# A change to a kernel

A Trainium2 kernel in raw Bass. Each change is traced through the code before it is run; then its result is given, and at the end why.

## The inputs

From the reference program:

~~~python
kernel_name = 'mk_xattn_ffn_d1_seqx_r8_2e5a33'
~~~

The reference program's inputs, by name, type and shape:

~~~text
x: float32 [32, 128, 128]
ctx_1024: float32 [32, 128, 128]
_lenS2: int32 [32]
L0_xattn_Wq: float32 [128, 128]
L0_xattn_Wk: float32 [128, 128]
L0_xattn_Wv: float32 [128, 128]
L0_xattn_Wo: float32 [128, 128]
L0_ffn_centroids: float32 [8, 128]
L0_ffn_gamma: float32 [8, 128]
L0_ffn_beta: float32 [8, 128]
L0_ffn_W1: float32 [8, 512, 128]
L0_ffn_b1: float32 [8, 512]
L0_ffn_W2: float32 [8, 128, 512]
L0_ffn_b2: float32 [8, 128]
~~~

## The kernel

This version passes the check below. Parts that the changes do not touch are left out, as marked.

~~~python
import struct
from contextlib import ExitStack
import concourse.bass as bass
from concourse import mybir
F32 = mybir.dt.float32
BF16 = mybir.dt.bfloat16
I32 = mybir.dt.int32
ALU = mybir.AluOpType
ACT = mybir.ActivationFunctionType
AX = mybir.AxisListType
def xattn_ffn_kernel(nc, x_dram, ctx_dram, lens_dram, wq_dram, wk_dram, wv_dram, wo_dram,
                     cent_dram, gamma_dram, beta_dram, w1_dram, b1_dram, w2_dram, b2_dram, out_dram):
    B, S, D = x_dram.shape
    P = 128
    H, DH = 16, D // 16
    CB = 4
    NCH = B // CB
    TOK = CB * S
    SG = 4
    SLOTS = CB * (H // SG)
    NPAIR = H // 2
    NT = 6
    HROWS = NT * DH
    SROWS = 2 * HROWS
    MROWS = SROWS + 3
    VW = 32
    QSCALE = float(DH) ** -0.5
    EPS = 1e-5
    ONE_ONE = struct.unpack("<f", struct.pack("<I", 0x3F803F80))[0]
    E, F, _ = w1_dram.shape
    FC = F // P
    T = B * S
    ROOM = T + P
    UN = 8
    NTILE = -(-(T // P + E - 1) // UN) * UN
    PW = 2 * D + 4
    GATE, TOKEN = 2 * D, 2 * D + 1
    NOWHERE = 1 << 20
    XT, QQ, CT, KK, VV, FT = 0, 1, 4, 6, 9, 12
    E_FIRST = 2
    PREPARE = (1, 3, 5, 8, 10, 12)
    SIDES = (range(FC // 2), range(FC // 2, FC))
    XN_AT = {6: (0, 1), 8: (2,), 10: (3,)}
    Z_AT = {12: (0,), 14: (1, 2), 15: (3,)}
    NPL = 7
    POS = SLOTS
    STEPS = NCH + 4
    assert S == P and D == P and DH == 8
    es = ExitStack()
    with es:
        def sb(name, shape, dt=F32):
            return es.enter_context(nc.sbuf_tensor(name, shape, dt))
        def psum(name, shape, dt=F32):
            return es.enter_context(nc.psum_tensor(name, shape, dt))
        def sem(name):
            return es.enter_context(nc.semaphore(name))
        q_scr = nc.dram_tensor("q_scr", (P, NT, TOK), BF16, kind="Internal").ap()
        k_scr = nc.dram_tensor("k_scr", (P, NT, TOK), BF16, kind="Internal").ap()
        m_scr = nc.dram_tensor("m_scr", (96, S), BF16, kind="Internal").ap()
        routed = nc.dram_tensor("routed", (E * ROOM + P, PW), F32, kind="Internal").ap()
        x_all = sb("x_all", [P, B, D])
# ... lines 62 to 67 left out
        q_parts = sb("q_parts", [P, 3, TOK], BF16)
        k_parts = sb("k_parts", [P, 3, TOK], BF16)
# ... lines 70 to 94 left out
        neg_half = sb("neg_half", [P, B])
# ... lines 96 to 113 left out
        centT = sb("centT", [P, E])
        f_stats = sb("f_stats", [P, CB, 6])
        f_mv = sb("f_mv", [P, CB, 2])
        f_neg_mean = sb("f_neg_mean", [P, CB])
        f_bias = sb("f_bias", [P, CB])
        f_vare = sb("f_vare", [P, CB])
        f_rstd = sb("f_rstd", [P, CB])
        f_rz = sb("f_rz", [P, CB])
        p_tmp = sb("p_tmp", [P, CB])
        eps_t = sb("eps_t", [P, CB])
        feats = sb("feats", [P, CB, D])
        featsT = sb("featsT", [P, TOK])
        rows = [sb(f"rows{i}", [P, CB, PW]) for i in range(2)]
# ... lines 127 to 133 left out
        before = sb("before", [P, E], BF16)
# ... lines 135 to 153 left out
        tile_expert = sb("tile_expert", [P, NTILE], I32)
# ... lines 155 to 171 left out
        names = ("weights_in ident_done x_in x_first lens_in ctx_in_s wt_done wt_copied const_done mask_done "
# ... lines 173 to 176 left out
                 "wo_done x1_done out_done0 out_done1 out_done2 out_done3 stack_init0 stack_init1 ones_init v_init pool_turn sp_turn "
                 "vec_in b2_in w_in0 w_in1 w_in2 w_in3 w1t_done w2t_done w1raw_ready w2T_ready beta_done w1T_ready b1_ready "
                 "route_init stat_step stats_ready route_vars pl_step feats_ready z_ready residual_ready best_ready choice_step here_ready before_ready rank_read fT_done fT_ready score_done "
                 "gate_exp place_step place_ready onehot_ready rank_done row_ready score_read vec_turn token_next scattered vec_turned vecT_ready "
                 "count_done table_step pad_ready padded0 padded1 table_ready tile_in0 tile_in1 tile_in2 tile_in3 tile_in4 tile_in5 tile_in6 tile_in7 "
                 "zt_done zT_ready up_done0 up_done1 w1_here w2_here hidT_ready0 hidT_ready1 down_done ysum_ready y_ready").split()
        s = {n: sem(n) for n in names}
        block = es.enter_context(nc.Block())
        CREDIT = 2
        PV_CREDIT = 4
        def load_expert(engine, e):
            engine.dma_start(w1_stage[e % 4][:, :, :], w1_dram[e].rearrange("(c f) d -> f c d", f=P)).then_inc(s[f"w_in{e % 4}"], 16)
            engine.dma_start(w2_stage[e % 4][:, :], w2_dram[e]).then_inc(s[f"w_in{e % 4}"], 16)
        def pad(engine, i):
            engine.wait_ge(s["pad_ready"], 1)
            for e in range(i * E // 2, (i + 1) * E // 2):
                row = engine.value_load(pad_place[0:1, e:e + 1], min_val=0, max_val=E * ROOM - P)
                engine.dma_start(routed[bass.ds(row, P), :], empty[:, :]).then_inc(s[f"padded{i}"], 16)
        @block.sync
        def _(sp):
            sp.dma_start(x_all[:, 0:CB, :], x_dram[0:CB].rearrange("b t d -> t b d")).then_inc(s["x_first"], 16)
            sp.dma_start(lens_i[:, :], lens_dram.rearrange("(o b) -> o b", o=1).broadcast_to([P, B])).then_inc(s["lens_in"], 16)
            sp.dma_start(x_all[:, CB:2 * CB, :], x_dram[CB:2 * CB].rearrange("b t d -> t b d")).then_inc(s["x_first"], 16)
            for i, w in enumerate((wq_dram, wk_dram, wv_dram, wo_dram)):
                sp.dma_start(w_raw[:, i, :], w).then_inc(s["weights_in"], 16)
            def load_ctx(c):
                src = ctx_dram[bass.ds(CB * c, CB)]
                sp.dma_start(ctx_in[:, :, :], src.rearrange("b t d -> t b d")).then_inc(s["ctx_in_s"], 16)
                sp.dma_start(ctx_first[:, :, :], src[:, 0:1, :].rearrange("b o d -> o b d").broadcast_to([P, CB, D])).then_inc(s["ctx_in_s"], 16)
            load_ctx(0)
            with nc.allow_non_contiguous_dma(reason="8 x 128 values"):
# ... lines 208 to 211 left out
            for c in range(2, NCH, 2):
                sp.dma_start(x_all[:, CB * c:CB * (c + 2), :], x_dram[CB * c:CB * (c + 2)].rearrange("b t d -> t b d")).then_inc(s["x_in"], 16)
            for e in range(E_FIRST):
                load_expert(sp, e)
            def load_stack(r, half, columns):
                q_rows = q_scr.rearrange("(s i d) c t -> i (d c) s t", i=2, d=DH)
                for i in range(2):
                    sp.dma_start(q_stack[r][HROWS * i:HROWS * (i + 1), :, i, columns], q_rows[i][:, :, columns]).then_inc(s["stack_in"], 16)
                sp.dma_start(k_stack[r][0:SROWS, :, columns], k_scr.rearrange("(s i) c t -> (i c) s t", i=16)[:, :, columns]).then_inc(s["stack_in"], 16)
            def step(t, r):
                k = 2 * t + r
                known = isinstance(t, int)
                if not known or 1 <= k <= NCH:
                    if not known or k >= 3:
                        sp.wait_ge(s["st_done"], SLOTS * (k - 2))
                    sp.wait_ge(s["stack_in"], 96 * (k - 1) + 48)
                    sp.sem_inc(s["sp_turn"])
                    load_stack((r + 1) % 2, 1, slice(TOK // 2, TOK))
                if not known or k < NCH - 1:
                    sp.wait_ge(s["cT_done"], k + 1)
                    sp.sem_inc(s["sp_turn"])
                    load_ctx(k + 1)
                if not known or k < NCH:
                    if not (known and k == 0):
                        sp.wait_ge(s["stack_in"], 96 * k)
                    for ready, scr, (lo, hi), parts, (first, end) in (("q_hi", q_scr, (0, 3), q_parts, (0, 1)),
                                                                     ("q_mid", q_scr, (3, 5), q_parts, (1, 2)),
                                                                     ("q_lo", q_scr, (5, 6), q_parts, (2, 3)),
                                                                     ("k_hi", k_scr, (5, 6), k_parts, (0, 1)),
                                                                     ("k_mid", k_scr, (3, 5), k_parts, (0, 2)),
                                                                     ("k_lo", k_scr, (0, 3), k_parts, (0, 3))):
                        sp.wait_ge(s[ready], k + 1)
                        part = parts[:, first:end, :]
                        if hi - lo > end - first:
                            part = part.broadcast_to([P, hi - lo, TOK])
                        sp.dma_start(scr[:, lo:hi, :], part).then_inc(s["scr_written"], 16)
                    sp.wait_ge(s["scr_written"], 96 * (k + 1))
                    if not known or k >= 2:
                        sp.wait_ge(s["st_done"], SLOTS * (k - 2) + SLOTS // 2)
                    if known and k < 2:
                        sp.wait_ge(s[f"stack_init{r}"], 1)
                    sp.sem_inc(s["sp_turn"])
                    load_stack(r, 0, slice(0, TOK // 2))
            step(0, 0)
            for e in range(E_FIRST, 4):
                load_expert(sp, e)
            sp.dma_start(b2_row[:, :, :], b2_dram.rearrange("(o e) d -> o e d", o=1).broadcast_to([P, E, D])).then_inc(s["b2_in"], 16)
            step(0, 1)
            step(1, 0)
# ... lines 261 to 267 left out
            pad(sp, 0)
            sp.wait_ge(s["scattered"], 16 * (B + 1))
            for i in range(2):
                sp.wait_ge(s[f"padded{i}"], 16 * E // 2)
            sp.wait_ge(s["table_ready"], 1)
            def load_tile(t, q):
                i = UN * t + q
                if not (isinstance(t, int) and t == 0):
                    sp.wait_ge(s["y_ready"], i - UN + 1)
                    sp.sem_inc(s["sp_turn"])
                    sp.wait_ge(s[f"out_done{q % 4}"], 16 * (2 * t + q // 4 - 1))
                    sp.sem_inc(s["sp_turn"])
                row = sp.value_load(tile_row[0:1, bass.ds(i, 1)], min_val=0, max_val=E * ROOM)
                sp.dma_start(tile_in[q], routed[bass.ds(row, P), :]).then_inc(s[f"tile_in{q}"], 16)
# ... lines 282 to 289 left out
        def _(pool):
            def stack_constants(i):
                pool.memset(q_stack[i][:, :, :, :].rearrange("p a b t -> p (a b t)").bitcast(F32), 0.0).then_inc(s[f"stack_init{i}"], 1)
            def deviations(i, bs):
                pool.wait_ge(s["vare_ready"], i + 1)
                pool.tensor_tensor(rstd[:, bs], x_vare[:, bs], neg_half[:, bs], ALU.pow).then_inc(s["ln_pow"], 1)
# ... lines 296 to 308 left out
            def constants():
                pool.memset(v_blk[1][:, :, :, :], 0.0).then_inc(s["v_init"], 1)
                stack_constants(1)
                deviations(1, slice(2 * CB, B))
                pool.memset(empty[:, :], 0.0).then_inc(s["pool_turn"], 1)
                pool.memset(eps_t[:, :], EPS)
                pool.memset(ones16[:, :], 1.0)
                pool.memset(ones_e[:, :], 1.0)
                pool.memset(before[:, :], 0.0)
                for i in range(2):
                    pool.memset(rows[i][:, :, TOKEN + 1:PW], 0.0)
                pool.memset(upto[:, :], 1.0).then_inc(s["route_init"], 1)
                pool.wait_ge(s["route_init"], 1)
                pool.memset(empty[:, TOKEN:TOKEN + 1].bitcast(I32), NOWHERE).then_inc(s["route_init"], 1)
                pool.affine_select(out=upto[:, :], in_=upto[:, :], compare_op=ALU.is_gt, fill=0.0, base=0,
                                   pattern=[[1, P]], channel_multiplier=-1)
                pool.iota(expert_id[:, :], pattern=[[1, E]], base=0, channel_multiplier=0, allow_small_or_imprecise_dtypes=True)
                pool.iota(expert_base[:, :], pattern=[[ROOM, E]], base=0, channel_multiplier=0, allow_small_or_imprecise_dtypes=True)
                pool.iota(tile_bound[:, :], pattern=[[P, T // P]], base=0, channel_multiplier=0, allow_small_or_imprecise_dtypes=True)
                pool.iota(tile_id[:, :], pattern=[[1, NTILE]], base=0, channel_multiplier=0, allow_small_or_imprecise_dtypes=True)
                pool.iota(token_f[:, :], pattern=[[S, CB]], base=0, channel_multiplier=1,
                          allow_small_or_imprecise_dtypes=True).then_inc(s["route_init"], 1)
                pool.wait_ge(s["route_init"], 3)
                pool.dma_start(routed[E * ROOM:E * ROOM + P, :], empty[:, :]).then_inc(s["scattered"], 16)
            def route_vars(c):
                steps = ((f_rstd, f_vare[:, :], neg_half[:, 0:CB], ALU.pow), (p_tmp, f_rstd[:, :], f_rstd[:, :], ALU.mult),
                         (p_tmp, p_tmp[:, :], f_mv[:, :, 1], ALU.mult), (p_tmp, p_tmp[:, :], eps_t[:, :], ALU.add),
                         (p_tmp, p_tmp[:, :], neg_half[:, 0:CB], ALU.pow), (f_rz, p_tmp[:, :], f_rstd[:, :], ALU.mult),
                         (f_bias, f_rz[:, :], f_neg_mean[:, :], ALU.mult))
                pool.wait_ge(s["route_vars"], c + 1)
                if not (isinstance(c, int) and c == 0):
                    pool.wait_ge(s["z_ready"], CB * c)
                for i, (out, a, b, op) in enumerate(steps):
                    if i:
                        pool.wait_ge(s["pl_step"], NPL * c + i)
                    pool.tensor_tensor(out[:, :], a, b, op).then_inc(s["pl_step"], 1)
                assert NPL == len(steps)
            def residual(c, buf):
                if not (isinstance(c, int) and c == 0):
                    pool.wait_ge(s["scattered"], 16 + 16 * CB * (c - 1))
                pool.wait_ge(s["feats_ready"], c + 1)
                pool.tensor_tensor(rows[buf][:, :, D:2 * D], feats[:, :, :], x_all[:, bass.ds(CB * c, CB), :], ALU.add).then_inc(s["residual_ready"], 1)
            def scatter(c, buf):
                pool.wait_ge(s["residual_ready"], c + 1)
                pool.wait_ge(s["z_ready"], CB * (c + 1))
                pool.wait_ge(s["place_ready"], c + 1)
                pool.sem_inc(s["pool_turn"])
                for b in range(CB):
                    pool.indirect_dma_start(out=routed, out_offset=bass.IndirectOffsetOnAxis(ap=place[buf][:, b:b + 1], axis=0),
                                            in_=rows[buf][:, b, :], in_offset=None).then_inc(s["scattered"], 16)
            def low_part(k, parts, rest, ready, lo):
                pool.wait_ge(s[ready], k + 1)
                pool.tensor_tensor(parts[:, 2, :], rest[:, :], parts[:, 1, :], ALU.subtract).then_inc(s[lo], 1)
            def keep_columns(c, buf):
                if isinstance(c, int) and c == 0:
                    pool.wait_ge(s["v_init"], 2)
                if not (isinstance(c, int) and c < 2):
                    pool.wait_ge(s["pv_done"], PV_CREDIT + SLOTS * (c - 1))
                pool.sem_inc(s["pool_turn"])
                pool.tensor_copy(v_blk[buf][:, :, :, DH:2 * DH],
                                 keep[:, bass.ds(CB * c, CB)].unsqueeze(2).unsqueeze(3).broadcast_to([P, CB, H, DH])).then_inc(s["keep_cols"], 1)
            def step(t, r):
                k = 2 * t + r
                known = isinstance(t, int)
                if not known or k < NCH:
                    low_part(k, q_parts, q_rest, "q_mid", "q_lo")
                if not known or 1 <= k <= NCH:
                    keep_columns(k - 1, (r + 1) % 2)
                if not known or k < NCH:
                    low_part(k, k_parts, k_rest, "k_mid", "k_lo")
                if not known or 3 <= k < NCH + 3:
                    route_vars(k - 3)
                    residual(k - 3, (r + 1) % 2)
                if not known or 4 <= k < NCH + 4:
                    scatter(k - 4, r)
            step(0, 0)
            constants()
# ... lines 386 to 393 left out
            def store(t, q):
                pool.wait_ge(s["y_ready"], UN * t + q + 1)
                pool.sem_inc(s["pool_turn"])
                pool.indirect_dma_start(out=out_rows, out_offset=bass.IndirectOffsetOnAxis(ap=tile_in[q][:, TOKEN:TOKEN + 1].bitcast(I32), axis=0),
                                        in_=y_out[q % 4], in_offset=None, bounds_check=T - 1, oob_is_err=False).then_inc(s[f"out_done{q % 4}"], 16)
            with pool.Fori(0, NTILE // UN) as t:
                for q in range(UN):
                    store(t, q)
        @block.scalar
        def _(act):
# ... lines 404 to 407 left out
            def expert_weights(e):
                r = e % 2
                act.wait_ge(s["w1t_done"], e + 1)
                if e >= 2:
                    act.wait_ge(s["beta_done"], e - 1)
                    act.wait_ge(s["w1T_ready"], e - 1)
                act.activation(w1_rawT[r][:, :], st_bank[:, r].rearrange("p a b -> p (a b)"), ACT.Copy).then_inc(s["w1raw_ready"], 1)
                act.wait_ge(s["w2t_done"], e + 1)
                act.activation(w2T[:, e, :], pv_bank[:, r, :], ACT.Copy).then_inc(s["w2T_ready"], 1)
                if E_FIRST <= e and e + 2 < E:
                    load_expert(act, e + 2)
            def normalise(c, batches):
                act.wait_ge(s["ln_done"], (1 if isinstance(c, int) and c < 2 else 2))
                for b in batches:
                    act.activation(xn[:, b, :], x_all[:, bass.ds(CB * c + b, 1), :].rearrange("p o d -> p (o d)"), ACT.Identity,
                                   bias=x_bias[:, bass.ds(CB * c + b, 1)], scale=rstd[:, bass.ds(CB * c + b, 1)]).then_inc(s["xn_ready"], 1)
            def outputs_out(c, b):
                act.wait_ge(s["pv_done"], PV_CREDIT + SLOTS * c + 4 * b + 4)
                act.wait_ge(s["oq_done"], CB * c + b + 1)
                act.activation(oT_raw[:, b % 2, :], pv_bank[:, b % 2, :], ACT.Copy).then_inc(s["otraw_ready"], 1)
            def normed_out(c, b):
                act.wait_ge(s["onT_done"], 1 + CB * c + b + 1)
                act.activation(oT_norm[:, :], misc[:, 0:S], ACT.Copy).then_inc(s["onT_ready"], 1)
            def max_out(c, half):
                act.wait_ge(s["mt_done"], 2 * c + half + 1)
                if not (isinstance(c, int) and c == 0 and half == 0):
                    act.wait_ge(s["m_in"], 16 * (2 * c + half))
                act.activation(mT[:, :], mT_ps, ACT.Copy).then_inc(s["mT_ready"], 1)
                act.wait_ge(s["mT_ready"], 2 * c + half + 1)
                act.dma_start(m_scr, mT[:, :]).then_inc(s["m_written"], 16)
            def max_rows(c, half, buf):
                act.wait_ge(s["m_written"], 16 * (2 * c + half + 1))
                act.dma_start(q_stack[buf][SROWS:MROWS, :, :, 2 * S * half:2 * S * (half + 1)].rearrange("p s i t -> p (s i) t"),
                              m_scr.rearrange("(p h b) t -> p h (b t)", p=3, b=2)).then_inc(s["m_in"], 16)
            def step(t, r):
# ... lines 443 to 448 left out
                for pos in range(POS):
# ... lines 450 to 476 left out
                    if proj and pos == kk:
                        act.wait_ge(s["k_done"], k + 1)
                        act.activation(k_parts[:, 0, :], keys_bank[:, :], ACT.Copy).then_inc(s["k_hi"], 1)
                    if proj and pos == kk + 2:
                        act.wait_ge(s["k_rest_r"], k + 1)
                        act.activation(k_parts[:, 1, :], k_rest[:, :], ACT.Copy).then_inc(s["k_mid"], 1)
                    if st and pos in (5, 9, 13):
                        outputs_out(k - 2, (pos - 5) // 4)
# ... lines 485 to 498 left out
                    if pick and pos == 3:
                        act.wait_ge(s["best_ready"], k - 3)
                        act.activation(gate_e[:, :, :], best[:, :, :], ACT.Exp, scale=-1.0).then_inc(s["gate_exp"], 1)
                    if tail and pos == FT:
                        act.wait_ge(s["fT_done"], k - 2)
                        act.activation(featsT[:, :], pj_bank[:, :], ACT.Copy).then_inc(s["fT_ready"], 1)
                    if tail and pos in Z_AT:
                        act.wait_ge(s["pl_step"], NPL * (k - 2))
                        if not (known and k == 3):
                            act.wait_ge(s["scattered"], 16 + 16 * CB * (k - 4))
                        for b in Z_AT[pos]:
                            act.activation(rows[(r + 1) % 2][:, b, 0:D], x_all[:, bass.ds(CB * (k - 3) + b, 1), :].rearrange("p o d -> p (o d)"),
                                           ACT.Identity, bias=f_bias[:, b:b + 1], scale=f_rz[:, b:b + 1]).then_inc(s["z_ready"], 1)
                    if more and pos in XN_AT and not (known and k == 1):
                        act.wait_ge(s["xT_done"], k + 1)
                        normalise(k + 1, XN_AT[pos])
# ... lines 515 to 520 left out
            step(0, 0)
            act.wait_ge(s["vec_turned"], 1)
            act.activation(centT[:, :], pj_bank[:, 0:E], ACT.Copy)
            act.activation(b1T[:, :], pj_bank[:, 64:64 + E * FC], ACT.Copy).then_inc(s["vecT_ready"], 1)
            for e in range(E_FIRST):
                expert_weights(e)
# ... lines 527 to 533 left out
            for k in range(NCH - 2, STEPS):
                step(k // 2, k % 2)
            def fetch_w1(t, q):
                i = UN * t + q
                e = act.value_load(tile_expert[0:1, bass.ds(i, 1)], min_val=0, max_val=E - 1)
                if not (isinstance(t, int) and i < 2):
                    act.wait_ge(s["up_done1"], i - 1)
                act.activation(w1_now[q % 2][:, :], w1T[:, bass.ds(e, 1), :].rearrange("p o n -> p (o n)"), ACT.Copy).then_inc(s["w1_here"], 1)
            def turned_z(t, q):
                i = UN * t + q
                act.wait_ge(s["zt_done"], i + 1)
                if not (isinstance(t, int) and i < 4):
                    act.wait_ge(s["up_done1"], i - 3)
                act.activation(zT[q % 4], (misc, pj_bank)[q % 2][:, 0:P], ACT.Copy).then_inc(s["zT_ready"], 1)
            def hidden(t, q):
                i = UN * t + q
                e = act.value_load(tile_expert[0:1, bass.ds(i, 1)], min_val=0, max_val=E - 1)
                act.wait_ge(s["up_done1"], i + 1)
                if not (isinstance(t, int) and i < 2):
                    act.wait_ge(s["down_done"], i - 1)
                for c in SIDES[1]:
                    last = act.activation(hidT[q % 2][:, P * c:P * (c + 1)], st_bank[:, q % 2, c, :], ACT.Relu,
                                          bias=b1T[:, bass.ds(FC * e + c, 1)])
                last.then_inc(s["hidT_ready1"], 1)
            pad(act, 1)
            act.wait_ge(s["table_ready"], 1)
            fetch_w1(0, 0)
            turned_z(0, 0)
            turned_z(0, 1)
            def tiles_of(t, last):
                for q in range(UN):
                    if not (last and q == UN - 1):
                        fetch_w1(t if q < UN - 1 else t + 1, (q + 1) % UN)
                    hidden(t, q)
                    if not (last and q >= UN - 2):
                        turned_z(t if q < UN - 2 else t + 1, (q + 2) % UN)
            tiles_of(0, False)
# ... lines 571 to 574 left out
        def _(dve):
            dve.sem_inc(s["max_done"], CREDIT)
            dve.sem_inc(s["x1_done"], 1)
            def ones_rows(i):
                dve.memset(k_stack[i][SROWS:MROWS, :, :].rearrange("p s t -> p (s t)").bitcast(F32), ONE_ONE).then_inc(s["ones_init"], 1)
# ... lines 580 to 583 left out
            dve.wait_ge(s["mchunk"], 1)
            dve.tensor_scalar(nonempty[:, :], lens_f[:, :], 0.0, None, ALU.is_gt).then_inc(s["mchunk"], 1)
            dve.tensor_scalar(masked_f[:, :], lens_f[:, :], key_id[:, 0:1], None, ALU.is_le).then_inc(s["mchunk"], 1)
            dve.wait_ge(s["mchunk"], 3)
            dve.tensor_tensor(tmp_a[:, :], masked_f[:, :], nonempty[:, :], ALU.mult).then_inc(s["mchunk"], 1)
            dve.wait_ge(s["mchunk"], 4)
            dve.tensor_copy(masked_i[:, :], tmp_a[:, :]).then_inc(s["mchunk"], 1)
            dve.tensor_scalar(keep[:, :], tmp_a[:, :], -1.0, 1.0, ALU.mult, ALU.add).then_inc(s["mask_done"], 1)
            def x_stats(i, lo, hi):
                if i == 0:
                    dve.wait_ge(s["x_first"], 32)
# ... lines 595 to 618 left out
            def x_scales(i, lo, hi):
                dve.wait_ge(s["ln_pow"], i + 1)
                dve.tensor_tensor(rstd[:, lo:hi], rstd[:, lo:hi], nonempty[:, lo:hi], ALU.mult).then_inc(s["rstd_ready"], 1)
                dve.wait_ge(s["rstd_ready"], i + 1)
                dve.tensor_tensor(x_bias[:, lo:hi], x_neg_mean[:, lo:hi], rstd[:, lo:hi], ALU.mult).then_inc(s["ln_done"], 1)
            def mask_ctx(c):
                dve.tensor_copy(mask_chunk[:, :], masked_i[:, bass.ds(CB * c, CB)]).then_inc(s["mchunk"], 1)
                dve.wait_ge(s["mchunk"], 6 + c)
                dve.wait_ge(s["ctx_in_s"], 32 * (c + 1))
                dve.copy_predicated(ctx_in[:, :, :], mask_chunk[:, :].unsqueeze(2).broadcast_to([P, CB, D]), ctx_first[:, :, :]).then_inc(s["ctx_ready"], 1)
# ... lines 629 to 645 left out
            def expert_weights(e):
                r = e % 2
                dve.wait_ge(s["w1raw_ready"], e + 1)
                dve.tensor_scalar(w1T[:, e, :], w1_rawT[r][:, :], gammaT[:, e:e + 1], None, ALU.mult).then_inc(s["w1T_ready"], 1)
            def hidden_bias(e):
                r = e % 2
                dve.wait_ge(s["beta_done"], e + 1)
                br = b1T[:, FC * e:FC * (e + 1)]
                dve.tensor_tensor(br, st_bank[:, r, 0, 0:FC], br, ALU.add).then_inc(s["b1_ready"], 1)
            def row_stats(c, batches):
                dve.wait_ge(s["x1_done"], 1 + CB * c + batches[-1] + 1)
                for b in batches:
                    dve.bn_stats(f_stats[:, b, :], x_all[:, bass.ds(CB * c + b, 1), :]).then_inc(s["stat_step"], 1)
            def moments(c):
                if not (isinstance(c, int) and c == 0):
                    dve.wait_ge(s["pl_step"], NPL * c)
                dve.wait_ge(s["stat_step"], CB * (c + 1))
                dve.sem_inc(s["vec_turn"])
                for b in range(CB):
                    last = dve.bn_aggr(f_mv[:, b, :], f_stats[:, b, :])
                last.then_inc(s["stats_ready"], 1)
                dve.wait_ge(s["stats_ready"], c + 1)
                dve.tensor_scalar(f_neg_mean[:, :], f_mv[:, :, 0], -1.0, None, ALU.mult)
                dve.tensor_scalar(f_vare[:, :], f_mv[:, :, 1], EPS, None, ALU.add).then_inc(s["route_vars"], 1)
            def normalise_rows(c):
                dve.wait_ge(s["pl_step"], NPL * c + 1)
                if not (isinstance(c, int) and c == 0):
                    dve.wait_ge(s["residual_ready"], c)
                    dve.wait_ge(s["fT_done"], c)
                for b in range(CB):
                    last = dve.tensor_scalar(feats[:, b, :], x_all[:, bass.ds(CB * c + b, 1), :].rearrange("p o d -> p (o d)"),
                                             f_mv[:, b, 0:1], f_rstd[:, b:b + 1], ALU.subtract, ALU.mult)
                last.then_inc(s["feats_ready"], 1)
            wide = [P, CB, E]
            every_expert = expert_id[:, :].unsqueeze(1).broadcast_to(wide)
            def choose(c, part):
                n = 3 * c
                if part == 0:
                    dve.wait_ge(s["score_done"], c + 1)
                    dve.tensor_copy(score[:, :, :], score_ps.rearrange("p (b e) -> p b e", e=E)).then_inc(s["score_read"], 1)
                    dve.wait_ge(s["score_read"], c + 1)
                    dve.tensor_reduce(best[:, :, 0], score[:, :, :], AX.X, ALU.max).then_inc(s["best_ready"], 1)
                if part == 1:
                    dve.wait_ge(s["best_ready"], c + 1)
                    dve.tensor_tensor(cand[:, :, :], score[:, :, :], best[:, :, :].broadcast_to(wide), ALU.is_lt).then_inc(s["choice_step"], 1)
                if part == 2:
                    dve.wait_ge(s["choice_step"], n + 1)
                    dve.scalar_tensor_tensor(out=cand[:, :, :], in0=cand[:, :, :], scalar=float(E), in1=every_expert,
                                             op0=ALU.mult, op1=ALU.add).then_inc(s["choice_step"], 1)
                if part == 3:
                    dve.wait_ge(s["choice_step"], n + 2)
                    dve.tensor_reduce(choice[:, :, 0], cand[:, :, :], AX.X, ALU.min).then_inc(s["choice_step"], 1)
                if part == 4:
                    dve.wait_ge(s["choice_step"], n + 3)
                    dve.tensor_tensor(onehot[:, :, :], choice[:, :, :].broadcast_to(wide), every_expert, ALU.is_equal).then_inc(s["onehot_ready"], 1)
            def placing(c, buf, part):
                if part == 0:
                    dve.wait_ge(s["onehot_ready"], c + 1)
                    with nc.allow_low_precision(reason="counts up to 32"):
                        dve.tensor_reduce(here[:, :], onehot[:, :, :].rearrange("p b e -> p e b"), AX.X, ALU.add).then_inc(s["here_ready"], 1)
# ... lines 706 to 709 left out
                    dve.tensor_scalar(gate_e[:, :, :], gate_e[:, :, :], 1.0, None, ALU.add).then_inc(s["place_step"], 1)
                if part == 1:
                    dve.wait_ge(s["rank_read"], c + 1)
                    dve.tensor_tensor(place_f[:, :, :], place_f[:, :, :], onehot[:, :, :], ALU.mult).then_inc(s["place_step"], 1)
# ... lines 714 to 720 left out
                    dve.tensor_copy(rows[buf][:, :, TOKEN].bitcast(I32), token_f[:, :]).then_inc(s["row_ready"], 1)
                    with nc.allow_low_precision(reason="whole numbers below 2**24, one of them not zero"):
                        dve.tensor_reduce(place[buf][:, :], place_f[:, :, :], AX.X, ALU.add).then_inc(s["place_ready"], 1)
                    dve.wait_ge(s["row_ready"], c + 1)
                    dve.tensor_scalar(token_f[:, :], token_f[:, :], float(TOK), None, ALU.add).then_inc(s["token_next"], 1)
                    dve.wait_ge(s["token_next"], c + 1)
            def weigh(c, b):
                oq = misc[:, :].rearrange("q (h w) -> q h w", w=VW)
                n = CB * c + b
                dve.wait_ge(s["oq_done"], CREDIT + n + 1)
                dve.reciprocal(z_inv[:, :, :], oq[:, :, DH:DH + 1]).then_inc(s["zinv_ready"], 1)
                dve.wait_ge(s["zinv_ready"], n + 1)
                dve.wait_ge(s["onT_done"], 1 + n)
                dve.tensor_tensor(o_norm[:, :, :], oq[:, :, 0:DH], z_inv[:, :, :].broadcast_to([P, H, DH]), ALU.mult).then_inc(s["on_ready"], 1)
            def add_to_x(c, b):
                dve.wait_ge(s["wo_done"], CB * c + b + 1)
                xr = x_all[:, bass.ds(CB * c + b, 1), :].rearrange("p o d -> p (o d)")
                dve.tensor_tensor(xr, misc[:, S:2 * S], xr, ALU.add).then_inc(s["x1_done"], 1)
# ... lines 739 to 816 left out
            def link(ins):
                n[0] += 1
                ins.then_inc(s["table_step"], 1)
                dve.wait_ge(s["table_step"], n[0])
            dve.wait_ge(s["count_done"], 1)
            link(dve.tensor_copy(count[:, :], pj_bank[:, 0:E]))
            dve.tensor_tensor(pad_place[:, :], count[:, :], expert_base[:, :], ALU.add).then_inc(s["pad_ready"], 1)
# ... lines 824 to 834 left out
            dve.tensor_scalar(tile_expert[:, :], tile_e[:, :, 0], float(E - 1), None, ALU.min)
            dve.tensor_scalar(tile_row[:, :], tile_b[:, :, 0], float(P), float(E * ROOM), ALU.mult, ALU.min).then_inc(s["table_ready"], 1)
            dve.wait_ge(s["table_ready"], 1)
            dve.wait_ge(s["b2_in"], 16)
            def expert_of(i):
                return dve.value_load(tile_expert[0:1, bass.ds(i, 1)], min_val=0, max_val=E - 1)
            def fetch_w2(t, q, e):
                i = UN * t + q
                if not (isinstance(t, int) and i < 2):
                    dve.wait_ge(s["down_done"], i - 1)
                dve.tensor_copy(w2_now[q % 2][:, :], w2T[:, bass.ds(e, 1), :].rearrange("p o n -> p (o n)")).then_inc(s["w2_here"], 1)
            def hidden(t, q, e):
                i = UN * t + q
                dve.wait_ge(s["up_done0"], i + 1)
                if not (isinstance(t, int) and i < 2):
                    dve.wait_ge(s["down_done"], i - 1)
                for c in SIDES[0]:
                    last = dve.tensor_scalar(hidT[q % 2][:, P * c:P * (c + 1)], s_bank[:, q % 2, c, :],
                                             b1T[:, bass.ds(FC * e + c, 1)], 0.0, ALU.add, ALU.max)
                last.then_inc(s["hidT_ready0"], 1)
            def finish(t, q, e):
                i = UN * t + q
                dve.wait_ge(s["down_done"], i + 1)
                dve.tensor_tensor(y_sum[q % 2], pv_bank[:, q % 2, 0:D], b2_row[:, bass.ds(e, 1), :].rearrange("p o n -> p (o n)"),
                                  ALU.add).then_inc(s["ysum_ready"], 1)
                if not (isinstance(t, int) and i < 4):
                    dve.wait_ge(s[f"out_done{q % 4}"], 16 * (2 * t + q // 4))
                dve.wait_ge(s["ysum_ready"], i + 1)
                dve.scalar_tensor_tensor(out=y_out[q % 4], in0=y_sum[q % 2], scalar=tile_in[q][:, GATE:GATE + 1],
                                         in1=tile_in[q][:, D:2 * D], op0=ALU.mult, op1=ALU.add).then_inc(s["y_ready"], 1)
            def tiles_of(t, first):
                e_last = None if first else expert_of(UN * t - 1)
                e = expert_of(UN * t)
                for q in range(UN):
                    hidden(t, q, e)
                    fetch_w2(t, q, e)
                    e_next = expert_of(UN * t + q + 1) if q < UN - 1 else None
                    if not (first and q == 0):
                        finish(t if q else t - 1, (q - 1) % UN, e_last)
                    e_last, e = e, e_next
            tiles_of(0, True)
            with dve.Fori(1, NTILE // UN) as t:
                tiles_of(t, False)
            finish(NTILE // UN - 1, UN - 1, expert_of(NTILE - 1))
        @block.tensor
        def _(pe):
            pe.sem_inc(s["pv_done"], PV_CREDIT)
# ... lines 882 to 889 left out
            def expert_weights(e):
                r = e % 2
                pe.wait_ge(s[f"w_in{e % 4}"], 32 * (e // 4 + 1))
                if e >= 2:
                    pe.wait_ge(s["b1_ready"], e - 1)
                    pe.wait_ge(s["w2T_ready"], e - 1)
                for c in range(FC):
                    last = pe.transpose(st_bank[:, r, c, :], w1_stage[e % 4][:, c, :], ident[:, :])
                last.then_inc(s["w1t_done"], 1)
                for c in range(FC):
                    last = pe.transpose(pv_bank[:, r, P * c:P * (c + 1)], w2_stage[e % 4][:, P * c:P * (c + 1)], ident[:, :])
                last.then_inc(s["w2t_done"], 1)
            def beta_part(e):
                pe.wait_ge(s["w1raw_ready"], e + 1)
                for c in range(FC):
                    last = pe.matmul(st_bank[:, e % 2, 0, c:c + 1], w1_rawT[e % 2][:, P * c:P * (c + 1)], betaT[:, e:e + 1], start=True, stop=True)
                last.then_inc(s["beta_done"], 1)
            def queries_first(c, b):
                n = CB * c + b
                pe.wait_ge(s["otraw_ready"], CREDIT + n + 1)
                pe.wait_ge(s["x1_done"], 1 + n)
                for g in range(4):
                    last = pe.transpose(misc[:, S * g:S * (g + 1)], oT_raw[:, b % 2, S * g:S * (g + 1)], ident[:, :])
                last.then_inc(s["oq_done"], 1)
            def heads_first(c, b):
                pe.wait_ge(s["on_ready"], CB * c + b + 1)
                pe.transpose(misc[:, 0:S], o_norm[:, :, :].rearrange("q h d -> q (h d)"), ident[:, :]).then_inc(s["onT_done"], 1)
            def through_wo(c, b):
                pe.wait_ge(s["onT_ready"], CB * c + b + 1)
                pe.matmul(misc[:, S:2 * S], oT_norm[:, :], wT[:, 3, :], start=True, stop=True).then_inc(s["wo_done"], 1)
            def turn_max(c, half):
                pe.wait_ge(s["mp_ready"], 2 * c + half + 1)
                if not (isinstance(c, int) and c == 0 and half == 0):
                    pe.wait_ge(s["mT_ready"], 2 * c + half)
                pe.transpose(mT_ps, m_parts[:, :, :, :].rearrange("q p h b -> q (p h b)"), ident16[:, :]).then_inc(s["mt_done"], 1)
            def weighed(c, b, g, buf):
                n = SG * b + g
                if n == 0:
                    pe.wait_ge(s["v_ready"], CB * (c + 1))
                    pe.wait_ge(s["keep_cols"], c + 1)
                if g == 0:
                    pe.wait_ge(s["otraw_ready"], CB * c + b + 1)
                pe.wait_ge(s["exp_done"], CREDIT + SLOTS * c + n + 1)
                for j in range(SG):
                    last = pe.matmul(pv_bank[32 * j:32 * (j + 1), b % 2, S * g:S * (g + 1)], v_blk[buf][:, b, SG * g + j, :],
                                     e_ring[:, n % 4, j, :], start=True, stop=True)
                last.then_inc(s["pv_done"], 1)
# ... lines 937 to 1078 left out
            def turn_z(t, q):
                pe.wait_ge(s[f"tile_in{q}"], 16 * (t + 1))
                pe.transpose((misc, pj_bank)[q % 2][:, 0:P], tile_in[q][:, 0:D], ident[:, :]).then_inc(s["zt_done"], 1)
            def up(t, q):
                i = UN * t + q
                pe.wait_ge(s["zT_ready"], i + 1)
                pe.wait_ge(s["w1_here"], i + 1)
                for side in range(2):
                    if not (isinstance(t, int) and i < 2):
                        pe.wait_ge(s[f"hidT_ready{side}"], i - 1)
                    for c in SIDES[side]:
                        last = pe.matmul((s_bank, st_bank)[side][:, q % 2, c, :], w1_now[q % 2][:, P * c:P * (c + 1)], zT[q % 4], start=True, stop=True)
                    last.then_inc(s[f"up_done{side}"], 1)
            def down(t, q):
                i = UN * t + q
                pe.wait_ge(s["w2_here"], i + 1)
                pe.wait_ge(s["hidT_ready0"], i + 1)
                pe.wait_ge(s["hidT_ready1"], i + 1)
                if not (isinstance(t, int) and i < 2):
                    pe.wait_ge(s["ysum_ready"], i - 1)
                for c in range(FC):
                    last = pe.matmul(pv_bank[:, q % 2, 0:D], hidT[q % 2][:, P * c:P * (c + 1)], w2_now[q % 2][:, D * c:D * (c + 1)],
                                     start=(c == 0), stop=(c == FC - 1))
                last.then_inc(s["down_done"], 1)
            def tiles_of(t, first, last):
                for q in range(UN):
                    up(t, q)
                    if not (first and q == 0):
                        down(t if q else t - 1, (q - 1) % UN)
                    if not (last and q >= UN - 2):
                        turn_z(t if q < UN - 2 else t + 1, (q + 2) % UN)
# ... lines 1110 to 1117 left out
_INS = ['x', 'ctx_1024', '_lenS2', 'L0_xattn_Wq', 'L0_xattn_Wk', 'L0_xattn_Wv', 'L0_xattn_Wo', 'L0_ffn_centroids',
        'L0_ffn_gamma', 'L0_ffn_beta', 'L0_ffn_W1', 'L0_ffn_b1', 'L0_ffn_W2', 'L0_ffn_b2']
_OUT = (32, 128, 128)
def kernel(**inputs):
# ... lines 1122 to 1127 left out
    for name in _INS:
        a = _np.ascontiguousarray(inputs[name])
        arrays[f"in_{name}_dram"] = a
        args.append(nc.dram_tensor(f"in_{name}_dram", a.shape, _mybir.dt.from_np(a.dtype), kind="ExternalInput").ap())
    out = nc.dram_tensor("out_dram", _OUT, F32, kind="ExternalOutput").ap()
# ... lines 1133 to 1136 left out
~~~

## The check

Each version is built for the chip and then run in the instruction-level simulator with its race detector on. The run must end, and the outputs must be finite and agree with the reference within bounds. A version can fail by a data race, a semaphore race, a deadlock, NaN or inf, wrong values, a read of memory that it has not written, or a refusal by the build. The simulator fills memory that was never written with NaN and refuses most reads of bytes that still belong to an earlier tile.

## Change 1, to the kernel above

~~~diff
--- before.py
+++ after.py
@@ -41,8 +41,7 @@
     PREPARE = (1, 3, 5, 8, 10, 12)
     SIDES = (range(FC // 2), range(FC // 2, FC))
     XN_AT = {6: (0, 1), 8: (2,), 10: (3,)}
-    Z_AT = {12: (0,), 14: (1, 2), 15: (3,)}
-    NPL = 7
+    NPL = 5
     POS = SLOTS
     STEPS = NCH + 4
     assert S == P and D == P and DH == 8
@@ -114,11 +113,8 @@
         centT = sb("centT", [P, E])
         f_stats = sb("f_stats", [P, CB, 6])
         f_mv = sb("f_mv", [P, CB, 2])
-        f_neg_mean = sb("f_neg_mean", [P, CB])
-        f_bias = sb("f_bias", [P, CB])
         f_vare = sb("f_vare", [P, CB])
         f_rstd = sb("f_rstd", [P, CB])
-        f_rz = sb("f_rz", [P, CB])
         p_tmp = sb("p_tmp", [P, CB])
         eps_t = sb("eps_t", [P, CB])
         feats = sb("feats", [P, CB, D])
@@ -333,11 +329,8 @@
             def route_vars(c):
                 steps = ((f_rstd, f_vare[:, :], neg_half[:, 0:CB], ALU.pow), (p_tmp, f_rstd[:, :], f_rstd[:, :], ALU.mult),
                          (p_tmp, p_tmp[:, :], f_mv[:, :, 1], ALU.mult), (p_tmp, p_tmp[:, :], eps_t[:, :], ALU.add),
-                         (p_tmp, p_tmp[:, :], neg_half[:, 0:CB], ALU.pow), (f_rz, p_tmp[:, :], f_rstd[:, :], ALU.mult),
-                         (f_bias, f_rz[:, :], f_neg_mean[:, :], ALU.mult))
+                         (p_tmp, p_tmp[:, :], neg_half[:, 0:CB], ALU.pow))
                 pool.wait_ge(s["route_vars"], c + 1)
-                if not (isinstance(c, int) and c == 0):
-                    pool.wait_ge(s["z_ready"], CB * c)
                 for i, (out, a, b, op) in enumerate(steps):
                     if i:
                         pool.wait_ge(s["pl_step"], NPL * c + i)
@@ -348,9 +341,15 @@
                     pool.wait_ge(s["scattered"], 16 + 16 * CB * (c - 1))
                 pool.wait_ge(s["feats_ready"], c + 1)
                 pool.tensor_tensor(rows[buf][:, :, D:2 * D], feats[:, :, :], x_all[:, bass.ds(CB * c, CB), :], ALU.add).then_inc(s["residual_ready"], 1)
+            def normalise_again(c, buf):
+                if not (isinstance(c, int) and c == 0):
+                    pool.wait_ge(s["scattered"], 16 + 16 * CB * (c - 1))
+                pool.wait_ge(s["pl_step"], NPL * (c + 1))
+                pool.wait_ge(s["feats_ready"], c + 1)
+                pool.tensor_tensor(rows[buf][:, :, 0:D], feats[:, :, :], p_tmp[:, :].unsqueeze(2).broadcast_to([P, CB, D]), ALU.mult).then_inc(s["z_ready"], 1)
             def scatter(c, buf):
                 pool.wait_ge(s["residual_ready"], c + 1)
-                pool.wait_ge(s["z_ready"], CB * (c + 1))
+                pool.wait_ge(s["z_ready"], c + 1)
                 pool.wait_ge(s["place_ready"], c + 1)
                 pool.sem_inc(s["pool_turn"])
                 for b in range(CB):
@@ -379,6 +378,7 @@
                 if not known or 3 <= k < NCH + 3:
                     route_vars(k - 3)
                     residual(k - 3, (r + 1) % 2)
+                    normalise_again(k - 3, (r + 1) % 2)
                 if not known or 4 <= k < NCH + 4:
                     scatter(k - 4, r)
             step(0, 0)
@@ -502,13 +502,6 @@
                     if tail and pos == FT:
                         act.wait_ge(s["fT_done"], k - 2)
                         act.activation(featsT[:, :], pj_bank[:, :], ACT.Copy).then_inc(s["fT_ready"], 1)
-                    if tail and pos in Z_AT:
-                        act.wait_ge(s["pl_step"], NPL * (k - 2))
-                        if not (known and k == 3):
-                            act.wait_ge(s["scattered"], 16 + 16 * CB * (k - 4))
-                        for b in Z_AT[pos]:
-                            act.activation(rows[(r + 1) % 2][:, b, 0:D], x_all[:, bass.ds(CB * (k - 3) + b, 1), :].rearrange("p o d -> p (o d)"),
-                                           ACT.Identity, bias=f_bias[:, b:b + 1], scale=f_rz[:, b:b + 1]).then_inc(s["z_ready"], 1)
                     if more and pos in XN_AT and not (known and k == 1):
                         act.wait_ge(s["xT_done"], k + 1)
                         normalise(k + 1, XN_AT[pos])
@@ -539,15 +532,15 @@
                 if not (isinstance(t, int) and i < 2):
                     act.wait_ge(s["up_done1"], i - 1)
                 act.activation(w1_now[q % 2][:, :], w1T[:, bass.ds(e, 1), :].rearrange("p o n -> p (o n)"), ACT.Copy).then_inc(s["w1_here"], 1)
+                return e
             def turned_z(t, q):
                 i = UN * t + q
                 act.wait_ge(s["zt_done"], i + 1)
                 if not (isinstance(t, int) and i < 4):
                     act.wait_ge(s["up_done1"], i - 3)
                 act.activation(zT[q % 4], (misc, pj_bank)[q % 2][:, 0:P], ACT.Copy).then_inc(s["zT_ready"], 1)
-            def hidden(t, q):
+            def hidden(t, q, e):
                 i = UN * t + q
-                e = act.value_load(tile_expert[0:1, bass.ds(i, 1)], min_val=0, max_val=E - 1)
                 act.wait_ge(s["up_done1"], i + 1)
                 if not (isinstance(t, int) and i < 2):
                     act.wait_ge(s["down_done"], i - 1)
@@ -561,10 +554,11 @@
             turned_z(0, 0)
             turned_z(0, 1)
             def tiles_of(t, last):
+                e = act.value_load(tile_expert[0:1, bass.ds(UN * t, 1)], min_val=0, max_val=E - 1)
                 for q in range(UN):
-                    if not (last and q == UN - 1):
-                        fetch_w1(t if q < UN - 1 else t + 1, (q + 1) % UN)
-                    hidden(t, q)
+                    e_next = None if last and q == UN - 1 else fetch_w1(t if q < UN - 1 else t + 1, (q + 1) % UN)
+                    hidden(t, q, e)
+                    e = e_next
                     if not (last and q >= UN - 2):
                         turned_z(t if q < UN - 2 else t + 1, (q + 2) % UN)
             tiles_of(0, False)
@@ -665,12 +659,12 @@
                     last = dve.bn_aggr(f_mv[:, b, :], f_stats[:, b, :])
                 last.then_inc(s["stats_ready"], 1)
                 dve.wait_ge(s["stats_ready"], c + 1)
-                dve.tensor_scalar(f_neg_mean[:, :], f_mv[:, :, 0], -1.0, None, ALU.mult)
                 dve.tensor_scalar(f_vare[:, :], f_mv[:, :, 1], EPS, None, ALU.add).then_inc(s["route_vars"], 1)
             def normalise_rows(c):
                 dve.wait_ge(s["pl_step"], NPL * c + 1)
                 if not (isinstance(c, int) and c == 0):
                     dve.wait_ge(s["residual_ready"], c)
+                    dve.wait_ge(s["z_ready"], c)
                     dve.wait_ge(s["fT_done"], c)
                 for b in range(CB):
                     last = dve.tensor_scalar(feats[:, b, :], x_all[:, bass.ds(CB * c + b, 1), :].rearrange("p o d -> p (o d)"),
@@ -852,11 +846,13 @@
                     last = dve.tensor_scalar(hidT[q % 2][:, P * c:P * (c + 1)], s_bank[:, q % 2, c, :],
                                              b1T[:, bass.ds(FC * e + c, 1)], 0.0, ALU.add, ALU.max)
                 last.then_inc(s["hidT_ready0"], 1)
-            def finish(t, q, e):
+            def add_b2(t, q, e):
                 i = UN * t + q
                 dve.wait_ge(s["down_done"], i + 1)
                 dve.tensor_tensor(y_sum[q % 2], pv_bank[:, q % 2, 0:D], b2_row[:, bass.ds(e, 1), :].rearrange("p o n -> p (o n)"),
                                   ALU.add).then_inc(s["ysum_ready"], 1)
+            def finish(t, q):
+                i = UN * t + q
                 if not (isinstance(t, int) and i < 4):
                     dve.wait_ge(s[f"out_done{q % 4}"], 16 * (2 * t + q // 4))
                 dve.wait_ge(s["ysum_ready"], i + 1)
@@ -868,14 +864,17 @@
                 for q in range(UN):
                     hidden(t, q, e)
                     fetch_w2(t, q, e)
+                    if not (first and q == 0):
+                        add_b2(t if q else t - 1, (q - 1) % UN, e_last)
                     e_next = expert_of(UN * t + q + 1) if q < UN - 1 else None
                     if not (first and q == 0):
-                        finish(t if q else t - 1, (q - 1) % UN, e_last)
+                        finish(t if q else t - 1, (q - 1) % UN)
                     e_last, e = e, e_next
             tiles_of(0, True)
             with dve.Fori(1, NTILE // UN) as t:
                 tiles_of(t, False)
-            finish(NTILE // UN - 1, UN - 1, expert_of(NTILE - 1))
+            add_b2(NTILE // UN - 1, UN - 1, expert_of(NTILE - 1))
+            finish(NTILE // UN - 1, UN - 1)
         @block.tensor
         def _(pe):
             pe.sem_inc(s["pv_done"], PV_CREDIT)
~~~

### Trace

1. The hunks, in order.
 - Constants: `Z_AT` goes and `NPL` becomes 5.
 - SBUF: `f_neg_mean`, `f_bias` and `f_rz` ([P, CB]) go.
 - `route_vars`: the last two pool steps and the wait on `z_ready` at `CB * c` go.
 - New pool function `normalise_again(c, buf)`: reads `feats` and `p_tmp`, writes `rows[buf][:, :, 0:D]`, increments `z_ready` once per chunk.
 - `scatter` waits `z_ready` at `c + 1`; the pool `step` calls the new function after `residual`.
 - Scalar `step`: the `Z_AT` block goes, with its waits on `pl_step` and `scattered`.
 - Scalar tile loop: `fetch_w1` returns `e`; `hidden` takes `e`.
 - Vector: the `f_neg_mean` op goes; `normalise_rows` gains a wait on `z_ready`; `finish` is split into `add_b2` and `finish`.

2. Are the values the same? Before, z was `x * f_rz + f_bias`, with `f_rz = p_tmp * f_rstd` and `f_bias = f_rz * f_neg_mean`, that is (x - mean) * rstd * p_tmp. `normalise_rows` writes `feats` with `f_mv[:, b, 0:1], f_rstd[:, b:b + 1], ALU.subtract, ALU.mult`, that is (x - mean) * rstd. The new product `feats * p_tmp` is the same quantity in fp32, up to rounding. After five steps `p_tmp` holds (var * rstd² + eps)^-0.5, written by step index 4, `(p_tmp, p_tmp[:, :], neg_half[:, 0:CB], ALU.pow)`.

3. `pl_step` counts. Chunk c contributes 5: for c = 0 the steps wait 1, 2, 3, 4 and end at 5; for c = 3 the waits are 16 to 19 and the end is 20; for c = 7 the end is 40. `assert NPL == len(steps)` holds at 5. `moments(c)` waits 5c, so every pool read of `f_vare` and `f_mv` for c-1 is done. `normalise_rows(c)` waits 5c + 1, which is exactly the `f_rstd` write. `normalise_again(c)` waits 5(c + 1), so `p_tmp` is complete on all cores before the read. All printed users follow the new constant.

4. `p_tmp` overwritten too early? `normalise_again(c-1)` reads it, and the wait on `z_ready` in `route_vars(c)` is gone. Step 0 of chunk c writes only `f_rstd`. Step 1, the first `p_tmp` write, sits behind `pool.wait_ge(s["pl_step"], NPL * c + i)` with i = 1. That increment comes from step 0, queued after `normalise_again(c-1)` on Pool. The Trainium skill's GPSIMD page says an instruction completes only when all eight cores are done, and each core takes its shares in sequence; so each core has finished the earlier read. For c = 1: the wait is for 6, and step 0 of chunk 1 is issued after `normalise_again(0)`. Closed by that wait.

5. `f_rstd` overwritten while Vector still reads it? Step 0 of chunk c follows `residual(c-1)` in the Pool program, and that waits `feats_ready` at c, incremented by the last op of `normalise_rows(c-1)`. Pool's own readers of chunk c-1 were waited through `pl_step`. Ordered.

6. `feats`. Writer: Vector, `last.then_inc(s["feats_ready"], 1)`; the reader waits `feats_ready` at c + 1. In the other direction `normalise_rows(c)` now has `dve.wait_ge(s["z_ready"], c)` beside `residual_ready` and `fT_done`. For c = 1 it needs `z_ready` 1, which `normalise_again(0)` gives; for c = 7 it needs 7, from chunk 6. Both Pool readers are covered.

7. `rows[buf]`. In step k the chunk is k-3 and buf is (r+1)%2, the parity of c; `scatter(k - 4, r)` uses the other buffer. The new write waits `scattered` at 16 + 64(c-1). For c = 2 that is 80: the initial 16 plus chunk 0's 64, the earlier user of buffer 0. For c = 7 it is 400: 16 plus chunks 0 to 5. At that point only chunks up to c-2 have been issued, because `scatter(c-1)` comes later in the same step, so a later DMA's partial increments cannot fill the count. Columns 0:D do not overlap D:2D or GATE/TOKEN. `scatter(c)` waits `z_ready` at c + 1, which has one increment per chunk, reaching 8 at c = 7. The z write is complete before the DMA reads it.

8. Deadlock over the new waits? `normalise_again(c)` waits for Pool's own five steps, for `feats_ready` already demanded by `residual(c)`, and for `scattered` already demanded there. `normalise_rows(c)` waits for `normalise_again(c-1)`, which needs Pool's own five steps of c-1, feats of c-1 and older scatters. `scatter(c)` runs one step after its z was issued. There is no cycle in the printed waits.

9. Waits removed with the Scalar block: `pl_step` and `scattered` at 16 + 16·CB·(k-4). Did anyone rely on the latter through Scalar? Vector's `placing(c, buf)` writes GATE, TOKEN and `place[buf]`, which `scatter(c-2)` reads. A path existed: Scalar waited for that scatter in step c+3, then incremented `gate_exp` for c in step c+4. A second path is `normalise_rows(c+1)`, through `residual_ready`, but only if it precedes `placing(c)`, and there is no such call for the last chunk. Whether `placing` carries its own wait on `scattered` stands in left-out lines, so the printed text cannot decide it. This remains a residual risk, not a finding.

10. Operand legality. The new op is a Pool `tensor_tensor`, all fp32 and in SBUF. `p_tmp[:, :].unsqueeze(2).broadcast_to([P, CB, D])` is a step of 0 along the free dimension, with partitions in dim 0 only; the output has row step PW. GpSimd touches no PSUM here. SBUF use shrinks. No printed line still names the removed buffers or `Z_AT`.

11. Scalar tile loop. `tiles_of(t)` loads the expert for tile UN*t, then `hidden(t, q, e)` uses it. `fetch_w1(t, q+1)` returns the expert of tile 8t+q+1, which becomes `e` for the next trip. At t = 0: tile 0 uses `tile_expert[0]`, q = 0 fetches tile 1, and q = 7 fetches tile 8, whose value is dropped because the next call reloads tile 8. In the last call at q = 7 `e_next` is None and is not used again. Reads follow `act.wait_ge(s["table_ready"], 1)`. The two live values per trip are fewer than the three Vector already holds.

12. Vector tile loop. `add_b2(i-1)` keeps its `down_done` wait and `ysum_ready` increment; only the next expert's load now falls between it and `finish(i-1)`. Can `y_sum[q % 2]` be overwritten while being read? The add for i follows the wait on `ysum_ready` of i-1, whose add was queued after the reader of i-2; the Vector queue is strict FIFO, so that reader is finished. `finish` keeps the waits on `out_done` and on `ysum_ready` at i + 1. At t = 0, q = 0 both are skipped; the tail calls both for tile NTILE-1 with its own expert.

13. Weighing. The printed lines show no fault. The riskiest new access is `normalise_again` reading `p_tmp` on Pool after the `z_ready` wait left `route_vars`; the `pl_step` wait before step 1 closes it. The remaining doubt is step 9's left-out wait, along with any hidden use of `z_ready` at the old count. A pass is the likely forecast.

Verdict before the run: it passes the check (chance of passing: 82 in 100).

### Result

The version passed the check.

## Why change 1 passed

A near version failed with a semaphore race:

~~~text
SemaphoreRace: Pool (I-1049) waits for semaphore $209 scattered >= 400, which can be met by Pool (I-1012) (incremented it to 352), Pool (I-1015) (incremented it to 368), Pool (I-1018) (incremented it to 384), Pool (I-1021) (incremented it to 400) and also by Pool (I-1038) (incremented it to 416), Pool (I-1041) (incremented it to 432), Pool (I-1044) (incremented it to 448), Pool (I-1047) (incremented it to 464): on hardware the wait may pass after either.
~~~

From that version to this one (the hunks that bear on the fault; 2 others are left out):

~~~diff
--- before.py
+++ after.py
@@ -376,10 +378,7 @@
                 if not known or 3 <= k < NCH + 3:
                     route_vars(k - 3)
-                if known and k == STEPS - 2:
-                    scatter(k - 4, r)
-                if not known or 3 <= k < NCH + 3:
                     residual(k - 3, (r + 1) % 2)
                     normalise_again(k - 3, (r + 1) % 2)
-                if not known or 4 <= k < NCH + 4 and k != STEPS - 2:
+                if not known or 4 <= k < NCH + 4:
                     scatter(k - 4, r)
             step(0, 0)
~~~

The place most easily broken is the `scattered` wait that guards `rows[buf]`. In `residual` and `normalise_again` Pool waits `scattered` at `16 + 16 * CB * (c - 1)`, which is 400 for c = 7: 16 plus six chunks of 64. A wait on a shared DMA semaphore is sound only if each increment that it does not count is ordered after the wait or after the increments that it counts. Here `scatter(k - 4, r)` stands after both calls in the step, so when c = 7 waits, only chunks 0 to 5 have been issued and 400 is their exact total with the initial 16.

The near version issued `scatter(k - 4, r)` before `residual` when `k == STEPS - 2`. With NCH = 8 (B is 32, CB is 4), STEPS is 12, so k = 10: chunk 6's four DMAs were queued before chunk 7's wait for 400. The message shows this: increments to 352, 368, 384 and 400, and also to 416, 432, 448 and 464, can meet it. The rule comes from the message; the Trainium skill's DMA page gives the same reason, that partial completions of a later DMA in flight can fill the count. The passing version drops that early call.

The trace in hindsight. Step 7 decided it: `scatter(c-1)` "comes later in the same step", with 80 for c = 2 and 400 for c = 7, both correct on recount.

Step 4 holds. The wait at `NPL * c + i` with i = 1 is met only when all eight cores have finished step 0 of chunk c, and a core that has finished its share of step 0 has finished its earlier share of `normalise_again(c-1)`.

Step 9 rested on left-out lines of `placing`; the pass settles that doubt for the simulator, while the chip's behaviour there was not run.

To carry over. When a wait on a semaphore shared by several DMAs moves, or a DMA moves past it, count which DMAs have been issued by then: the awaited value must equal the total of those issued, unless the increments beyond it are ordered after the increments that the wait counts.
